# A change to a kernel

A Trainium2 kernel in Tile for eight cores. Each change is traced through the code before it is run; then its result is given, and at the end why.

## The inputs

From the reference program:

~~~python
kernel_name = 'mk_prb_d2_jaxref_r8_ee9512'
~~~

The reference program's inputs, by name, type and shape, before any split over the cores:

~~~text
L0_attn_x: bfloat16 [8, 512, 128]
L0_attn_kernel: bfloat16 [3, 16, 128, 64]
L0_attn_WO: bfloat16 [1, 1024, 128]
L0_ffn_W_r: bfloat16 [128, 128]
L0_ffn_W_k: bfloat16 [128, 128]
L0_ffn_W_v: bfloat16 [128, 128]
L0_ffn_mu_r: bfloat16 [128]
L0_ffn_mu_k: bfloat16 [128]
L1_attn_Wq: bfloat16 [256, 128]
L1_attn_Wk: bfloat16 [256, 128]
L1_attn_Wv: bfloat16 [128, 128]
L1_attn_Wo: bfloat16 [128, 128]
L1_attn_gamma: bfloat16 [16]
L1_attn_beta: bfloat16 [16]
L1_ffn_router_w: bfloat16 [8, 128]
L1_ffn_w1: bfloat16 [8, 128, 512]
L1_ffn_b1: bfloat16 [8, 512]
L1_ffn_w2: bfloat16 [8, 512, 128]
L1_ffn_b2: bfloat16 [8, 128]
~~~

## The kernel

This version passes the check below.

~~~python
import concourse.bass as bass
import concourse.tile as tile
from concourse import mybir
from concourse.masks import make_identity
F32 = mybir.dt.float32
BF = mybir.dt.bfloat16
I32 = mybir.dt.int32
ALU = mybir.AluOpType
ACT = mybir.ActivationFunctionType
AX = mybir.AxisListType
ET = mybir.EngineType
S = 512
C = 128
H0 = 16
D0 = 64
E = 8
HID = 512
CAP = 129
ROUNDS = 7
GUARD = 40.0
FORCE_SAFE = False
def input_shard_spec():
    return {"L0_attn_x": (("core_a", "core_b", "hbm"), None, None)}
class Plan:
    def __init__(self, slots, start, given):
        self.ops, self.slots, self.start, self.given = [], dict(slots), dict(start), dict(given)
    def op(self, eng, dur, fn, needs=(), gives=(), alloc=None, frees=None):
        self.ops.append(dict(eng=eng, dur=dur, fn=fn, needs=tuple(needs), gives=tuple(gives), alloc=alloc, frees=frees, i=len(self.ops)))
    def run(self):
        ops = self.ops
        maker = {t: o for o in ops for t in o["gives"]}
        users = {}
        for o in ops:
            for t in o["needs"]:
                assert t in maker or t in self.given, t
                users.setdefault(t, []).append(o)
        prio = {}
        def rank(o):
            if o["i"] not in prio:
                prio[o["i"]] = o["dur"] + max([rank(u) + 0.2 for t in o["gives"] for u in users.get(t, [])], default=0.0)
            return prio[o["i"]]
        for o in ops:
            rank(o)
        done = {t: (v, None) for t, v in self.given.items()}
        free = dict(self.start)
        avail = {c: [0.0] * n for c, n in self.slots.items()}
        held = {}
        users_ = {}
        for o in ops:
            users_[o["frees"]] = users_.get(o["frees"], 0) + 1
        left = list(ops)
        order = []
        while left:
            best = None
            for o in left:
                if any(t not in done for t in o["needs"]):
                    continue
                t0 = free[o["eng"]]
                for t in o["needs"]:
                    w, e = done[t]
                    t0 = max(t0, w + (0.13 if e == o["eng"] else 0.2))
                if o["alloc"]:
                    a = avail[o["alloc"][0]]
                    if not a:
                        continue
                    t0 = max(t0, min(a))
                key = (round(t0, 1), -prio[o["i"]], o["i"])
                if best is None or key < best[0]:
                    best = (key, t0, o)
            assert best is not None, [o["gives"] for o in left]
            _, t0, o = best
            left.remove(o)
            end = t0 + o["dur"]
            free[o["eng"]] = end
            if o["alloc"]:
                a = avail[o["alloc"][0]]
                a.remove(min(a))
                held[o["alloc"][1]] = o["alloc"][0]
            if o["frees"]:
                users_[o["frees"]] -= 1
                if not users_[o["frees"]]:
                    avail[held.pop(o["frees"])].append(end + 0.2)
            for t in o["gives"]:
                done[t] = (end, o["eng"])
            order.append((t0, o["i"], o))
        order.sort(key=lambda x: x[:2])
        return [o for _, _, o in order]
def kernel(tc, ins, outs):
    nc = tc.nc
    out = outs[0]
    x_in = ins["L0_attn_x"]
    V, A, T, G = nc.vector, nc.scalar, nc.tensor, nc.gpsimd
    with (
        tc.sbuf_pool(name="const", bufs=1) as cp,
        tc.sbuf_pool(name="work", bufs=2) as wp,
        tc.psum_pool(name="psA", bufs=2) as psA,
        tc.psum_pool(name="psM", bufs=4) as psM,
    ):
        def mm():
            return psM.tile([128, 512], F32, name="mm", tag="mm")
        def mmb():
            return psM.tile([128, 512], BF, name="mmb", tag="mm")
        def big():
            return psA.tile([128, 2, 512], F32, name="sc", tag="sc")
        def flat(ap):
            return ap.rearrange("p a b -> p (a b)")
        def col(i, base=0):
            lo_ = base + 256 * (i // 2) + i % 2
            return slice(lo_, lo_ + 255, 2)
        def paired(ap):
            return ap.rearrange("c (h p t) -> c h t p", h=2, t=2)
        x_sb = cp.tile([128, 4, C], BF, name="x_sb")
        ker = ins["L0_attn_kernel"]
        wq = cp.tile([128, H0, D0], BF, name="wq")
        wk = cp.tile([128, H0, D0], BF, name="wk")
        wv = cp.tile([128, H0, D0], BF, name="wv")
        kv = [ker[i].rearrange("h m d -> m h d") for i in range(3)]
        HG = 4
        nc.sync.dma_start(out=x_sb[:].rearrange("p (h t) c -> p h (t c)", h=2), in_=x_in[0].rearrange("(h p t) c -> p h (t c)", h=2, t=2))
        nc.scalar.dma_start(out=wq[:, 0:HG], in_=kv[0][:, 0:HG])
        nc.sync.dma_start(out=wk[:, 0:HG], in_=kv[1][:, 0:HG])
        nc.scalar.dma_start(out=wq[:, HG:], in_=kv[0][:, HG:])
        nc.sync.dma_start(out=wk[:, HG:], in_=kv[1][:, HG:])
        nc.sync.dma_start(out=wv[:, 0:8], in_=kv[2][:, 0:8])
        nc.sync.dma_start(out=wv[:, 8:16], in_=kv[2][:, 8:16])
        wsm = cp.tile([128, 3, C], BF, name="wsm")
        for i, n in enumerate(["L0_ffn_W_r", "L0_ffn_W_k", "L0_ffn_W_v"]):
            nc.sync.dma_start(out=wsm[:, i, :], in_=ins[n][:, :])
        rows = cp.tile([1, 2 * C + 32], BF, name="rows")
        wo0 = cp.tile([128, 8, C], BF, name="wo0")
        wo_v = ins["L0_attn_WO"][0].rearrange("(d j hh) m -> hh d j m", j=8, hh=2)
        for hh in range(2):
            nc.sync.dma_start(out=wo0[64 * hh:64 * hh + 64, :, :], in_=wo_v[hh])
        w1qk = cp.tile([128, 4, C], BF, name="w1qk")
        nc.sync.dma_start(out=w1qk[:, 0:2, :], in_=ins["L1_attn_Wq"].rearrange("(i p) c -> p i c", p=128))
        nc.sync.dma_start(out=w1qk[:, 2:4, :], in_=ins["L1_attn_Wk"].rearrange("(i p) c -> p i c", p=128))
        w1vo = cp.tile([128, 2, C], BF, name="w1vo")
        nc.sync.dma_start(out=w1vo[:, 0, :], in_=ins["L1_attn_Wv"][:, :])
        nc.sync.dma_start(out=w1vo[:, 1, :], in_=ins["L1_attn_Wo"][:, :])
        rw = cp.tile([E, C], BF, name="rw")
        nc.sync.dma_start(out=rw[:], in_=ins["L1_ffn_router_w"][:, :])
        w1 = cp.tile([128, E, HID], BF, name="w1")
        hT = cp.tile([128, E, 4, S], BF, name="hT")
        w1b = hT[:].rearrange("p e k s -> p (e k s)")[:, 0:E * HID].rearrange("p (e h) -> p e h", e=E)
        w1_v = ins["L1_ffn_w1"].rearrange("e d h -> d e h")
        nc.sync.dma_start(out=w1[:], in_=w1_v)
        nc.sync.dma_start(out=w1b, in_=w1_v[127:128].to_broadcast([128, E, HID]))
        w2 = cp.tile([128, E, 4, C], BF, name="w2")
        nc.sync.dma_start(out=w2[:], in_=ins["L1_ffn_w2"].rearrange("e (k p) d -> p e k d", p=128))
        b2p = cp.tile([128, C], BF, name="b2p")
        ms = tc.manual_schedule(engines={ET.PE, ET.Activation, ET.DVE, ET.Pool})
        ms.__enter__()
        ident = cp.tile([128, 128], BF, name="ident")
        nhalf = cp.tile([128, 4], F32, name="nhalf")
        dum = cp.tile([1, 1], F32, name="dum")
        onesf = cp.tile([128, 128], F32, name="onesf")
        xnT = cp.tile([128, S + 2], BF, name="xnT")
        ones1 = cp.tile([1, 1], BF, name="ones1")
        identf = cp.tile([128, 128], F32, name="identf")
        bd = cp.tile([128, 8, 16], BF, name="bd")
        bdf = flat(bd[:])
        cent = cp.tile([128, 128], BF, name="cent")
        par = cp.tile([128, 2], F32, name="par")
        wide = cp.tile([128, 8], F32, name="wide")
        jst = cp.tile([128, ROUNDS], F32, name="jst")
        jv = cp.tile([128, 1], F32, name="jv")
        ii = cp.tile([128, 1], I32, name="ii")
        m127 = cp.tile([128, 2], F32, name="m127")
        G.iota(ii[:], pattern=[[0, 1]], base=0, channel_multiplier=1)
        G.memset(bd[:], 1.0)
        G.affine_select(out=bd[:], in_=bd[:], pattern=[[-16, 8], [0, 16]], compare_op=ALU.is_ge, fill=0.0, base=0, channel_multiplier=1)
        G.affine_select(out=bd[:], in_=bd[:], pattern=[[16, 8], [0, 16]], compare_op=ALU.is_ge, fill=0.0, base=15, channel_multiplier=-1)
        make_identity(nc, ident[:])
        G.memset(nhalf[:], -0.5)
        G.memset(onesf[:], 1.0)
        G.memset(dum[:], 0.0)
        G.memset(xnT[:, 0:2], 0.0)
        V.tensor_scalar(out=ii[:], in0=ii[:], scalar1=15, scalar2=None, op0=ALU.bitwise_and)
        V.tensor_copy(out=jv[:], in_=ii[:])
        V.tensor_scalar(out=jv[:], in0=jv[:], scalar1=1.0, scalar2=None, op0=ALU.add)
        for r in range(ROUNDS):
            V.tensor_scalar(out=jst[:, r:r + 1], in0=jv[:], scalar1=float(16.0 ** -(r + 1)), scalar2=None, op0=ALU.mult)
        V.tensor_copy(out=wide[:], in_=bd[:, :, 0])
        for o in range(2):
            V.tensor_reduce(out=par[:, o:o + 1], in_=wide[:, o:8:2], axis=AX.X, op=ALU.add)
        V.scalar_tensor_tensor(out=cent[:], in0=bdf, scalar=-1.0 / 16, in1=ident[:], op0=ALU.mult, op1=ALU.add)
        ssq = cp.tile([128, 2, 2], F32, name="ssq")
        safe = cp.tile([128, 3], F32, name="safe")
        lim = -1.0 if FORCE_SAFE else 2.0 * GUARD * 65536.0 / 128.0
        def sumsq(grp):
            hs = slice(0, HG) if grp == 0 else slice(HG, H0)
            n = (HG if grp == 0 else H0 - HG) * D0
            for i, w in enumerate([wq, wk]):
                junk = wp.tile([128, 1024], BF, name="junk", tag="junk")
                A.activation(out=junk[:, 0:n], in_=flat(w[:, hs]), func=ACT.Square, accum_out=ssq[:, grp, i:i + 1])
        def guard(grp):
            p = mm()
            for i in range(2):
                T.matmul(p[:, 0:1], lhsT=onesf[:], rhs=ssq[:, grp, i:i + 1], start=(i == 0), stop=(i == 1))
            V.tensor_scalar(out=safe[:, grp:grp + 1], in0=p[:, 0:1], scalar1=lim, scalar2=None, op0=ALU.is_lt)
        def both():
            V.tensor_tensor(out=safe[:, 2:3], in0=safe[:, 0:1], in1=safe[:, 1:2], op=ALU.mult)
        sumsq(0)
        def ln_stats(src, n, pow_now=True):
            st = wp.tile([128, 4, 6], F32, name="st")
            mv = wp.tile([128, 4, 2], F32, name="mv")
            for t in range(n):
                V.bn_stats(out=st[:, t, :], in_=src[t])
            for t in range(n):
                V.bn_aggr(out=mv[:, t, :], in_=st[:, t, :])
            ve = wp.tile([128, 4], F32, name="ve")
            V.tensor_scalar(out=ve[:, 0:n], in0=mv[:, 0:n, 1], scalar1=1e-5, scalar2=None, op0=ALU.add)
            rs = wp.tile([128, 4], F32, name="rs")
            if not pow_now:
                return mv, rs, ve
            G.tensor_tensor(out=rs[:, 0:n], in0=ve[:, 0:n], in1=nhalf[:, 0:n], op=ALU.pow)
            return mv, rs
        def ln_apply(src, n, mv, rs, xn):
            for t in range(n):
                V.tensor_scalar(out=xn[:, t, :], in0=src[t], scalar1=mv[:, t, 0:1], scalar2=rs[:, t:t + 1], op0=ALU.subtract, op1=ALU.mult)
        wqs = cp.tile([128, H0, D0], BF, name="wqs")
        def fold_q(eng, grp, hs):
            eng.tensor_scalar(out=flat(wqs[:, hs]), in0=flat(wq[:, hs]), scalar1=safe[:, grp:grp + 1], scalar2=None, op0=ALU.mult)
        src0 = [x_sb[:, t, :] for t in range(4)]
        ln0 = [ln_stats(src0[2 * h:2 * h + 2], 2) for h in range(2)]
        xn = cp.tile([128, 4, C], BF, name="xn0")
        ln_apply(src0[0:2], 2, *ln0[0], xn[:, 0:2])
        guard(0)
        fold_q(V, 0, slice(0, HG))
        ln_apply(src0[2:4], 2, *ln0[1], xn[:, 2:4])
        nc.gpsimd.dma_start(out=rows[:, 0:C], in_=ins["L0_ffn_mu_r"][None, :])
        nc.gpsimd.dma_start(out=rows[:, C:2 * C], in_=ins["L0_ffn_mu_k"][None, :])
        nc.gpsimd.dma_start(out=rows[:, 2 * C:2 * C + 16], in_=ins["L1_attn_gamma"][None, :])
        nc.gpsimd.dma_start(out=rows[:, 2 * C + 16:2 * C + 32], in_=ins["L1_attn_beta"][None, :])
        sumsq(1)
        for h in range(2):
            tp = mmb()
            for t in range(2):
                T.transpose(tp[:, 128 * t:128 * t + 128], xn[:, 2 * h + t, :], ident[:])
            V.tensor_copy(out=xnT[:, 2 + 256 * h:258 + 256 * h].rearrange("c (p t) -> c t p", t=2), in_=tp[:, 0:256].rearrange("c (t p) -> c t p", t=2))
        xcur = xnT[:, 2:2 + S]
        SC = 1.0 / (D0 * D0 * H0)
        v_sb = cp.tile([128, 4, H0, D0 + 1], BF, name="v_sb")
        G.memset(v_sb[:, :, :, D0:D0 + 1], 1.0)
        qT = cp.tile([128, 8, S], BF, name="qT")
        kT = cp.tile([128, 8, S], BF, name="kT")
        attnT = cp.tile([128, 8, S], BF, name="attnT")
        pend = []
        later = []
        def projq(j):
            p = mm()
            T.matmul(p[:], lhsT=flat(wqs[:, 2 * j:2 * j + 2, :]), rhs=xcur, start=True, stop=True)
            pend.append(lambda: V.tensor_copy(out=qT[:, j, :], in_=p[:]))
        def projk(j):
            p = mm()
            T.matmul(p[:], lhsT=flat(wk[:, 2 * j:2 * j + 2, :]), rhs=xcur, start=True, stop=True)
            pend.append(lambda: V.tensor_copy(out=kT[:, j, :], in_=p[:]))
        def projv(half, kt):
            p = mm()
            T.matmul(p[:], lhsT=xnT[:, 2 + 128 * kt:2 + 128 * kt + 128], rhs=flat(wv[:, 8 * half:8 * half + 8, :]), start=True, stop=True)
            pend.append(lambda: V.tensor_copy(out=v_sb[:, kt, 8 * half:8 * half + 8, 0:D0], in_=p[:].rearrange("p (a b) -> p a b", a=8)))
        def copies():
            while pend:
                pend.pop(0)()
        units = [(j, h) for j in range(4) for h in range(2)] + [(j, 0) for j in range(4, 8)] + [(j, 1) for j in range(4, 8)]
        eTs, aps, scs = {}, {}, {}
        def score(u, c):
            j, half = units[u]
            sc = big()
            for w in range(2):
                kt = 2 * c + w
                for hh in range(2):
                    lo = 64 * hh
                    T.matmul(sc[:, hh, 256 * w:256 * w + 256], lhsT=kT[lo:lo + 64, j, 128 * kt:128 * kt + 128], rhs=qT[lo:lo + 64, j, 256 * half:256 * half + 256], start=True, stop=True)
            scs[u, c] = sc
        def expo(u, c):
            if c == 0:
                eTs[u] = wp.tile([128, 2, 2, 512], BF, name="eT", tag="eT", bufs=3)
            A.activation(out=eTs[u][:, c], in_=scs.pop((u, c))[:], func=ACT.Exp, scale=SC)
        xt = {}
        def av_pe(u):
            j, half = units[u]
            eT = eTs.pop(u)
            a = mm()
            xt[u] = a
            for hh in range(2):
                for qt in range(2):
                    o = 65 * (2 * hh + qt)
                    for kt in range(4):
                        lo = 256 * (kt % 2) + 128 * qt
                        T.matmul(a[:, o:o + 65], lhsT=eT[:, kt // 2, hh, lo:lo + 128], rhs=v_sb[:, kt, 2 * j + hh, :], start=(kt == 0), stop=(kt == 3))
        def av_norm(u):
            av4 = xt[u][:, 0:260].rearrange("p (h q c) -> p h q c", h=2, q=2)
            rec = wp.tile([128, 2, 2], F32, name="rec", tag="rec")
            V.reciprocal(out=rec[:], in_=av4[:, :, :, D0])
            ap = wp.tile([128, 2, 2 * D0], BF, name="ap", tag="ap", bufs=3)
            V.tensor_tensor(out=ap[:].rearrange("p q (h d) -> p h q d", h=2), in0=av4[:, :, :, 0:D0], in1=rec[:].unsqueeze(3).to_broadcast([128, 2, 2, D0]), op=ALU.mult)
            aps[u] = ap
        tps = {}
        def tp_pe(u):
            ap = aps.pop(u)
            t_ = mmb()[:, 0:256]
            for q in range(2):
                T.transpose(t_[:, 128 * q:128 * q + 128], ap[:, q, :], ident[:])
            tps[u] = t_
        def tp_copy(u):
            j, half = units[u]
            V.tensor_copy(out=attnT[:, j, 256 * half:256 * half + 256], in_=tps.pop(u))
        xr = cp.tile([128, 4, C], F32, name="xr")
        v1 = cp.tile([128, 4, 16, 9], BF, name="v1")
        wos = cp.tile([128, 8, C], BF, name="wos")
        def fold_o():
            G.tensor_scalar(out=flat(wos[:]), in0=flat(wo0[:]), scalar1=safe[:, 2:3], scalar2=None, op0=ALU.mult)
        def pool_consts():
            G.memset(ones1[:], 1.0)
            G.tensor_copy(out=xr[:], in_=x_sb[:])
            make_identity(nc, identf[:])
            G.memset(m127[:], 1.0)
            G.affine_select(out=m127[:, 0:1], in_=m127[:, 0:1], pattern=[[0, 1]], compare_op=ALU.is_ge, fill=0.0, base=126, channel_multiplier=-1)
            G.affine_select(out=m127[:, 1:2], in_=m127[:, 1:2], pattern=[[0, 1]], compare_op=ALU.is_ge, fill=0.0, base=-127, channel_multiplier=1)
            G.memset(v1[:, :, :, 8:9], 1.0)
            G.memset(b2p[:], 0.0)
            for e in range(E):
                nc.gpsimd.dma_start(out=b2p[16 * e:16 * e + 1, :], in_=ins["L1_ffn_b2"][e:e + 1, :])
            for e in range(E):
                G.tensor_tensor(out=w1[:, e, :], in0=w1[:, e, :], in1=w1b[:, e, :], op=ALU.subtract)
            nc.gpsimd.dma_start(out=w1[127:128, :, :], in_=ins["L1_ffn_b1"][None, :, :])
            for w in (w1qk, w1vo[:, 0:1, :], rw[:].unsqueeze(1)):
                p_, a_, c_ = w.shape
                G.tensor_tensor(out=w[:, :, :], in0=w[:, :, :], in1=w[:, :, C - 1:C].to_broadcast([p_, a_, c_]), op=ALU.subtract)
        cols = cp.tile([128, 4], F32, name="cols")
        grow = cp.tile([1, 2, 8, 16], BF, name="grow")
        gb = cp.tile([128, 2, 2], F32, name="gb")
        om = cp.tile([128, 2], F32, name="om")
        mur, muk, gam, bet = (cols[:, i:i + 1] for i in range(4))
        def columns():
            for i in range(2):
                V.tensor_copy(out=grow[:, i], in_=rows[:, 2 * C + 16 * i:2 * C + 16 * i + 16].unsqueeze(1).to_broadcast([1, 8, 16]))
            p = mm()
            for i, r in enumerate([rows[:, 0:C], rows[:, C:2 * C], flat(grow[:, 0]), flat(grow[:, 1])]):
                T.matmul(p[:, i:i + 1], lhsT=r, rhs=ones1[:], start=True, stop=True)
            V.tensor_copy(out=cols[:], in_=p[:, 0:4])
            for o in range(2):
                V.tensor_scalar(out=gb[:, o, :], in0=cols[:, 2:4], scalar1=par[:, o:o + 1], scalar2=None, op0=ALU.mult)
            V.tensor_scalar(out=om[:], in0=cols[:, 0:2], scalar1=-1.0, scalar2=1.0, op0=ALU.mult, op1=ALU.add)
        wrT = cp.tile([128, 2, C], BF, name="wrT")
        wkT = cp.tile([128, 2, C], BF, name="wkT")
        wvT = cp.tile([128, C], BF, name="wvT")
        def ffn_weights():
            t_ = mmb()
            for i in range(3):
                T.transpose(t_[:, 128 * i:128 * i + 128], wsm[:, i, :], ident[:])
            for i, (mu, w) in enumerate([(mur, wrT), (muk, wkT)]):
                V.tensor_scalar(out=w[:, 0, :], in0=t_[:, 128 * i:128 * i + 128], scalar1=mu, scalar2=None, op0=ALU.mult)
                V.tensor_scalar(out=w[:, 1, :], in0=t_[:, 128 * i:128 * i + 128], scalar1=om[:, i:i + 1], scalar2=None, op0=ALU.mult)
            V.tensor_scalar(out=wvT[:], in0=t_[:, 256:384], scalar1=0.5, scalar2=None, op0=ALU.mult)
        th = cp.tile([128, 512], F32, name="th")
        kr = cp.tile([128, 512], BF, name="kr")
        ka = cp.tile([128, 512], BF, name="ka")
        resid = cp.tile([128, 512], F32, name="resid")
        def ffn_r():
            zp = mm()
            for t in range(4):
                T.matmul(zp[:, 128 * t:128 * t + 128], lhsT=xnT[:, col(t, 2)], rhs=wrT[:, 0, :], start=True, stop=False)
                T.matmul(zp[:, 128 * t:128 * t + 128], lhsT=xnT[:, col(t, 1)], rhs=wrT[:, 1, :], start=False, stop=True)
            later.append(lambda: A.activation(out=th[:], in_=zp[:], func=ACT.Tanh, scale=0.5))
        def ffn_k():
            kp = mm()
            T.matmul(kp[:], lhsT=wkT[:, 0, :], rhs=xcur, start=True, stop=False)
            T.matmul(kp[:], lhsT=wkT[:, 1, :], rhs=xnT[:, 1:1 + S], start=False, stop=True)
            V.tensor_scalar(out=kr[:], in0=kp[:], scalar1=0.0, scalar2=None, op0=ALU.max)
            G.tensor_tensor(out=ka[:], in0=kr[:], in1=kr[:], op=ALU.mult)
        def ffn_v():
            vp = mm()
            for t in range(4):
                T.matmul(vp[:, 128 * t:128 * t + 128], lhsT=ka[:, col(t)], rhs=wvT[:], start=True, stop=True)
            V.scalar_tensor_tensor(out=resid[:], in0=th[:], scalar=1.0, in1=vp[:], op0=ALU.add, op1=ALU.mult)
        w1qkT = cp.tile([128, 4 * C], BF, name="w1qkT")
        wvo = cp.tile([128, 264], BF, name="wvo")
        def l1_weights_a():
            p = mm()
            for i in range(4):
                T.matmul(p[:, 128 * i:128 * i + 128], lhsT=w1qk[:, i, :], rhs=cent[:], start=True, stop=True)
            V.tensor_copy(out=w1qkT[:], in_=p[:])
        def l1_weights_b():
            t_ = mmb()
            for i in range(2):
                T.transpose(t_[:, 128 * i:128 * i + 128], w1vo[:, i, :], ident[:])
            T.transpose(t_[:, 256:264], rw[:], ident[0:8, 0:8])
            V.tensor_copy(out=wvo[:], in_=t_[:, 0:264])
        flag = cp.tile([1, 1], I32, name="flag")
        def set_flag():
            V.tensor_scalar(out=flag[:], in0=safe[0:1, 2:3], scalar1=-1.0, scalar2=1.0, op0=ALU.mult, op1=ALU.add)
        def fallback(fv):
            wqf = wq[:].rearrange("p a b -> p (a b)")
            wkf = wk[:].rearrange("p a b -> p (a b)")
            wof = wo0[:].rearrange("p a b -> p (a b)")
            xrf = xr[:].rearrange("p a b -> p (a b)")
            with tc.If(fv == 1, preferred_fallthrough_block=False):
                xp = wp.tile([128, 2, 2, 128], BF, name="xp", bufs=1)
                V.tensor_copy(out=xp[:], in_=paired(xcur))
                p = mm()
                pb = p[:].bitcast(BF)
                with tc.For_i(0, 8 * 128, 128) as woff, tc.For_i(0, S, 128) as toff:
                    ws = wp.tile([128, 4, 128], BF, name="ws", bufs=1)
                    for i, w in enumerate([wqf, wkf, wof]):
                        V.tensor_copy(out=ws[:, i, :], in_=w[:, bass.ds(woff, 128)])
                    xs = wp.tile([128, 128], BF, name="xs", bufs=1)
                    V.tensor_copy(out=xs[:], in_=xp[:].rearrange("c h t p -> c (h t p)")[:, bass.ds(toff, 128)])
                    vs = wp.tile([128, 4, 2 * (D0 + 1)], BF, name="vs", bufs=1)
                    V.tensor_copy(out=vs[:], in_=v_sb[:].rearrange("p k h c -> p k (h c)")[:, :, bass.ds((woff // 128) * (2 * (D0 + 1)), 2 * (D0 + 1))])
                    T.matmul(p[:], lhsT=ws[:, 1, :], rhs=xcur, start=True, stop=True)
                    ks = wp.tile([128, S], BF, name="ks", bufs=1)
                    V.tensor_copy(out=ks[:], in_=p[:])
                    T.matmul(p[:, 0:128], lhsT=ws[:, 0, :], rhs=xs[:], start=True, stop=True)
                    qs = wp.tile([128, 128], BF, name="qs", bufs=1)
                    V.tensor_copy(out=qs[:], in_=p[:, 0:128])
                    aps_ = wp.tile([128, 2 * D0], BF, name="aps", bufs=1)
                    for hh in range(2):
                        lo_ = 64 * hh
                        T.matmul(p[:], lhsT=qs[lo_:lo_ + 64, :], rhs=ks[lo_:lo_ + 64, :], start=True, stop=True)
                        mx = wp.tile([128, 1], F32, name="mx", bufs=1)
                        V.tensor_reduce(out=mx[:], in_=p[:], axis=AX.X, op=ALU.max)
                        V.tensor_scalar(out=mx[:], in0=mx[:], scalar1=-SC, scalar2=None, op0=ALU.mult)
                        pe = wp.tile([128, S], BF, name="pe", bufs=1)
                        A.activation(out=pe[:], in_=p[:], func=ACT.Exp, scale=SC, bias=mx[:])
                        for kt in range(4):
                            T.transpose(pb[:, 128 * kt:128 * kt + 128], pe[:, 128 * kt:128 * kt + 128], ident[:])
                        pT = wp.tile([128, S], BF, name="pT", bufs=1)
                        V.tensor_copy(out=pT[:], in_=pb[:, 0:512])
                        for kt in range(4):
                            T.matmul(p[:, 0:65], lhsT=pT[:, 128 * kt:128 * kt + 128], rhs=vs[:, kt, 65 * hh:65 * hh + 65], start=(kt == 0), stop=(kt == 3))
                        rec = wp.tile([128, 1], F32, name="recs", bufs=1)
                        V.reciprocal(out=rec[:], in_=p[:, 64:65])
                        V.tensor_scalar(out=aps_[:, lo_:lo_ + 64], in0=p[:, 0:64], scalar1=rec[:], scalar2=None, op0=ALU.mult)
                    T.transpose(pb[:, 0:128], aps_[:], ident[:])
                    aT = wp.tile([128, 128], BF, name="aT", bufs=1)
                    V.tensor_copy(out=aT[:], in_=pb[:, 0:128])
                    T.matmul(p[:, 0:128], lhsT=aT[:], rhs=ws[:, 2, :], start=True, stop=True)
                    V.tensor_tensor(out=xrf[:, bass.ds(toff, 128)], in0=xrf[:, bass.ds(toff, 128)], in1=p[:, 0:128], op=ALU.add)
        x1 = cp.tile([128, 4, C], F32, name="x1")
        x2o = cp.tile([128, S], BF, name="x2o")
        xn2 = cp.tile([128, 4, C], BF, name="xn2")
        pr = cp.tile([128, S], F32, name="pr")
        qn = cp.tile([128, 2, 2, S], BF, name="qn")
        kn = cp.tile([128, 2, S], BF, name="kn")
        yat = cp.tile([128, 4, 128], BF, name="yat")
        yT = cp.tile([128, S], BF, name="yT")
        lnst = {}
        def cs(h):
            return slice(256 * h, 256 * h + 256)
        def base(h):
            G.tensor_tensor(out=flat(xr[:, 2 * h:2 * h + 2]), in0=resid[:, cs(h)], in1=flat(xr[:, 2 * h:2 * h + 2]), op=ALU.add)
        wop = {}
        def wo_mm(h, js):
            if h not in wop:
                wop[h] = mm()
            op = wop[h]
            for t in range(2):
                for j in js:
                    T.matmul(op[:, 128 * t:128 * t + 128], lhsT=attnT[:, j, col(2 * h + t)], rhs=wos[:, j, :], start=(j == 0 and t == 0), stop=(j == 7 and t == 1))
        def wo_add(h):
            V.tensor_tensor(out=flat(x1[:, 2 * h:2 * h + 2]), in0=flat(xr[:, 2 * h:2 * h + 2]), in1=wop[h][:, 0:256], op=ALU.add)
            lnst[h] = ln_stats([x1[:, 2 * h + t, :] for t in range(2)], 2, pow_now=h == 0)
        def l1_norm(h):
            ln_apply([x1[:, 2 * h + t, :] for t in range(2)], 2, *lnst[h][:2], xn2[:, 2 * h:2 * h + 2])
        def ln_pow(h):
            _, rs, ve = lnst[h]
            G.tensor_tensor(out=rs[:, 0:2], in0=ve[:, 0:2], in1=nhalf[:, 0:2], op=ALU.pow)
        def x2_pe(h):
            t_ = mmb()
            for t in range(2):
                T.transpose(t_[:, 128 * t:128 * t + 128], xn2[:, 2 * h + t, :], ident[:])
            return t_
        def x2_dve(h, t_):
            tv = t_[:, 0:256].rearrange("c (t p) -> c t p", t=2)
            V.tensor_scalar(out=x2o[:, cs(h)].rearrange("c (p t) -> c t p", t=2), in0=tv, scalar1=m127[:, 0:1], scalar2=m127[:, 1:2], op0=ALU.mult, op1=ALU.add)
        lgs = []
        def router_pe():
            lp = mm()
            for t in range(4):
                T.matmul(lp[:, 8 * t:8 * t + 8], lhsT=x2o[:, 128 * t:128 * t + 128], rhs=wvo[:, 256:264], start=True, stop=True)
            return lp
        def router_max(lp):
            lpv = lp[:, 0:32].rearrange("p (t e) -> p t e", t=4)
            mx4 = wp.tile([128, 4], F32, name="mx4")
            V.tensor_reduce(out=mx4[:], in_=lpv, axis=AX.X, op=ALU.max)
            lg = wp.tile([128, 4, E], F32, name="lg")
            V.tensor_tensor(out=lg[:], in0=lpv, in1=mx4[:].unsqueeze(2).to_broadcast([128, 4, E]), op=ALU.subtract)
            lgs.append(lg)
        def router_tanh():
            A.activation(out=lgs[0][:], in_=lgs[0][:], func=ACT.Tanh, scale=0.5)
        def l1_router2():
            lg = lgs[0]
            rd = wp.tile([128, 4, E], F32, name="rd")
            V.tensor_scalar(out=rd[:], in0=lg[:], scalar1=-1.0, scalar2=1.0, op0=ALU.mult, op1=ALU.add)
            V.reciprocal(out=rd[:], in_=rd[:])
            V.scalar_tensor_tensor(out=lg[:], in0=lg[:], scalar=1.0, in1=rd[:], op0=ALU.add, op1=ALU.mult)
            sm = wp.tile([128, 4], F32, name="sm")
            V.tensor_reduce(out=sm[:], in_=lg[:], axis=AX.X, op=ALU.add)
            V.reciprocal(out=sm[:], in_=sm[:])
            prb = wp.tile([128, 4, E, 16], F32, name="prb")
            V.tensor_tensor(out=prb[:], in0=lg[:].unsqueeze(3).to_broadcast([128, 4, E, 16]), in1=sm[:].unsqueeze(2).unsqueeze(3).to_broadcast([128, 4, E, 16]), op=ALU.mult)
            lgs.append(prb)
        def pr_pe():
            prb = lgs[1]
            pp = mm()
            for t in range(4):
                T.transpose(pp[:, 128 * t:128 * t + 128], flat(prb[:, t]), identf[:])
            return pp
        qsq = cp.tile([128, 2, 2, 512], BF, name="qsq")
        qkn = cp.tile([128, 2, 2, 512], BF, name="qkn")
        va = cp.tile([128, 2, 64], F32, name="va")
        yy = cp.tile([128, 2, 64], F32, name="yy")
        t1 = cp.tile([128, 2, 64], F32, name="t1")
        def qk_pe(h, t):
            p = mm()
            c0 = 256 * h + 128 * t
            T.matmul(p[:], lhsT=x2o[:, c0:c0 + 128], rhs=w1qkT[:], start=True, stop=True)
            return p
        def qk_sq(h, t, p):
            A.activation(out=qsq[:, h, t], in_=p[:], func=ACT.Square, scale=0.25)
        def qk_red(h, t):
            V.tensor_reduce(out=va[:, h, 32 * t:32 * t + 32], in_=qsq[:, h, t].rearrange("p (g f) -> p g f", f=16), axis=AX.X, op=ALU.add)
        def qk_seed(h):
            V.tensor_scalar(out=va[:, h], in0=va[:, h], scalar1=1e-5, scalar2=None, op0=ALU.add)
            V.tensor_scalar(out=t1[:, h].bitcast(I32), in0=va[:, h].bitcast(I32), scalar1=1, scalar2=None, op0=ALU.arith_shift_right)
        def qk_newton(h):
            y_, t_, v_ = yy[:, h], t1[:, h], va[:, h]
            G.tensor_scalar(out=y_.bitcast(I32), in0=t_.bitcast(I32), scalar1=-1.0, scalar2=float(0x5F3759DF), op0=ALU.mult, op1=ALU.add)
            for _ in range(2):
                G.tensor_tensor(out=t_, in0=y_, in1=y_, op=ALU.mult)
                G.tensor_tensor(out=t_, in0=t_, in1=v_, op=ALU.mult)
                G.tensor_scalar(out=t_, in0=t_, scalar1=-0.5, scalar2=1.5, op0=ALU.mult, op1=ALU.add)
                G.tensor_tensor(out=y_, in0=y_, in1=t_, op=ALU.mult)
        def qk_norm(h, t, p):
            V.tensor_tensor(out=qkn[:, h, t].rearrange("p (g f) -> p g f", f=16), in0=p[:].rearrange("p (g f) -> p g f", f=16), in1=yy[:, h, 32 * t:32 * t + 32].unsqueeze(2).to_broadcast([128, 32, 16]), op=ALU.mult)
        def qk_tr(h, z):
            t_ = mmb()
            tv = t_[:].rearrange("p (i t c) -> p i t c", i=2, t=2)
            for i in range(2):
                for t in range(2):
                    T.transpose(tv[:, i, t, :], qkn[:, h, t, 256 * z + 128 * i:256 * z + 128 * i + 128], ident[:])
            return t_
        def qk_aff(h, z, t_):
            tf = t_[:].rearrange("p (i c) -> p i c", i=2)
            if z == 0:
                for o in range(2):
                    V.tensor_scalar(out=qn[:, :, o, cs(h)], in0=tf, scalar1=gb[:, o, 0:1], scalar2=gb[:, o, 1:2], op0=ALU.mult, op1=ALU.add)
            else:
                V.tensor_scalar(out=kn[:, :, cs(h)], in0=tf, scalar1=gam, scalar2=bet, op0=ALU.mult, op1=ALU.add)
        def v_pe(h):
            p = mm()
            for t in range(2):
                T.matmul(p[:, 128 * t:128 * t + 128], lhsT=x2o[:, 256 * h + 128 * t:256 * h + 128 * t + 128], rhs=wvo[:, 0:128], start=True, stop=True)
            return p
        def v_dve(h, p):
            V.tensor_copy(out=v1[:, 2 * h:2 * h + 2, :, 0:8], in_=p[:, 0:256].rearrange("p (t n d) -> p t n d", t=2, n=16))
        def expert_pe(e, h):
            p = big()
            pv = p[:].rearrange("p a (b c) -> p (a b) c", b=2)
            for k in range(4):
                T.matmul(pv[:, k, :], lhsT=w1[:, e, 128 * k:128 * k + 128], rhs=x2o[:, cs(h)], start=True, stop=True)
            return pv
        def expert_act(e, h, pv):
            A.activation(out=hT[:, e, :, cs(h)], in_=pv, func=ACT.Gelu)
        sqs = {}
        def sq_pe(h, hf, gp, kind):
            t0 = 2 * h
            if kind == "d":
                n, blocks = 256, [(0, t0, t0, 1), (128, t0 + 1, t0 + 1, 1)]
            elif kind == "l":
                n, blocks = 128, [(0, t0, t0 + 1, 1)]
            else:
                n, blocks = 256, [(0, kind, t0, 2)]
            p = big()
            for o in range(2):
                for col, st, q0, nq in blocks:
                    for w in range(2):
                        r0 = 32 * (2 * gp + w)
                        T.matmul(p[:, w, o * n + col:o * n + col + 128 * nq], lhsT=kn[r0:r0 + 32, hf, 128 * st:128 * st + 128], rhs=qn[r0:r0 + 32, hf, o, 128 * q0:128 * (q0 + nq)], start=True, stop=True)
            return p
        def sq_act(h, hf, gp, kind, p):
            n = 128 if kind == "l" else 256
            if kind in (0, 1):
                i = 2 * (2 * hf + gp)
                s_ = (qT, kT)[kind][:, i:i + 2, :].rearrange("p a (b c) -> p a b c", b=2)
            else:
                s_ = wp.tile([128, 2, 2, n], BF, name="s%s" % kind, tag="s%s" % kind, bufs=8)[:]
            A.activation(out=s_.rearrange("p a b c -> p a (b c)"), in_=p[:, :, 0:2 * n], func=ACT.Square, scale=0.25)
            sqs[h, hf, gp, kind] = s_
        def sq_mask(h, hf, gp):
            sv = sqs[h, hf, gp, "d"].rearrange("p a b (t c) -> p (a b t) c", c=128)
            G.affine_select(out=sv, in_=sv, pattern=[[0, 8], [1, 128]], compare_op=ALU.is_ge, fill=0.0, base=0, channel_multiplier=-1)
        def sqav(h, hf, gp, a):
            t0 = 2 * h
            d, l_ = sqs[h, hf, gp, "d"], sqs[h, hf, gp, "l"]
            for w in range(2):
                for o in range(2):
                    hd = 8 * hf + 2 * (2 * gp + w) + o
                    for t in range(2):
                        for st in range(t0 + t + 1):
                            if st < t0:
                                l = sqs[h, hf, gp, st][:, w, o, 128 * t:128 * t + 128]
                            elif st == t0 + t:
                                l = d[:, w, o, 128 * t:128 * t + 128]
                            else:
                                l = l_[:, w, o, :]
                            T.matmul(a[:, t, hd, :], lhsT=l, rhs=v1[:, st, hd, :], start=(st == 0), stop=(st == t0 + t))
        def avtile():
            return mm()[:, 0:288].rearrange("p (t n c) -> p t n c", t=2, n=16)
        def attn_norm(h, a):
            den = wp.tile([128, 2, 16], F32, name="den")
            V.tensor_scalar(out=den[:], in0=a[:, :, :, 8], scalar1=1e-5, scalar2=None, op0=ALU.add)
            V.reciprocal(out=den[:], in_=den[:])
            V.tensor_tensor(out=yat[:, 2 * h:2 * h + 2].rearrange("p t (n d) -> p t n d", d=8), in0=a[:, :, :, 0:8], in1=den[:].unsqueeze(3).to_broadcast([128, 2, 16, 8]), op=ALU.mult)
        def yt_pe(h):
            t_ = mmb()
            for t in range(2):
                T.transpose(t_[:, 128 * t:128 * t + 128], yat[:, 2 * h + t], ident[:])
            return t_
        def yt_dve(h, t_):
            V.tensor_copy(out=yT[:, cs(h)], in_=t_[:, 0:256])
        lo = cp.tile([128, 1], F32, name="lo")
        thr = cp.tile([128, 1], F32, name="thr")
        cmpj = cp.tile([128, S], BF, name="cmpj")
        def search_cmp(r):
            t_ = jst[:, 0:1] if r == 0 else thr[:]
            cnt = wp.tile([128, 1], F32, name="cnt")
            V.tensor_scalar(out=cmpj[:], in0=pr[:], scalar1=t_, scalar2=0.0, op0=ALU.is_ge, op1=ALU.add, accum_out=cnt[:])
            ind = wp.tile([128, 1], BF, name="ind", bufs=ROUNDS)
            V.tensor_scalar(out=ind[:], in0=cnt[:], scalar1=float(CAP) - 0.5, scalar2=float(16.0 ** -(r + 1)), op0=ALU.is_ge, op1=ALU.mult)
            return ind
        def search_pe(r, n, inds):
            for i in range(r + 1):
                T.matmul(n[:, r:r + 1], lhsT=bdf, rhs=inds[i][:], start=(i == 0), stop=(i == r))
        def search_upd(r, n):
            if r + 1 < ROUNDS:
                V.tensor_tensor(out=thr[:], in0=n[:, r:r + 1], in1=jst[:, r + 1:r + 2], op=ALU.add)
            else:
                V.tensor_copy(out=lo[:], in_=n[:, r:r + 1])
        gT = cp.tile([128, S], BF, name="gT")
        gt = cp.tile([128, 4, E], F32, name="gt")
        def gates_g():
            V.scalar_tensor_tensor(out=gT[:], in0=pr[:], scalar=lo[:], in1=pr[:], op0=ALU.is_ge, op1=ALU.mult)
        def gates_pe():
            t_ = mmb()
            for t in range(4):
                T.transpose(t_[:, 128 * t:128 * t + 128], gT[:, col(t)], ident[:])
            return t_
        def gates_dve(t_):
            V.tensor_copy(out=gt[:], in_=t_[:].rearrange("p (t e j) -> p t e j", t=4, e=8)[:, :, :, 0])
        mine = cp.tile([128, 4, C], BF, name="mine")
        def ao_pe(h):
            p = mm()
            for t in range(2):
                T.matmul(p[:, 128 * t:128 * t + 128], lhsT=yT[:, col(2 * h + t)], rhs=wvo[:, 128:256], start=True, stop=False)
                T.matmul(p[:, 128 * t:128 * t + 128], lhsT=gT[:, col(2 * h + t)], rhs=b2p[:], start=False, stop=True)
            return p
        def ao_dve(h, p):
            x1h = flat(x1[:, 2 * h:2 * h + 2])
            V.tensor_tensor(out=x1h, in0=p[:, 0:256], in1=x1h, op=ALU.add)
        def y_pe(h, e):
            p = mm()
            for t in range(2):
                for k in range(4):
                    T.matmul(p[:, 128 * t:128 * t + 128], lhsT=hT[:, e, k, col(2 * h + t)], rhs=w2[:, e, k, :], start=(k == 0), stop=(k == 3))
            return p
        def y_dve(h, e, p):
            for t in range(2):
                dst = mine if e == E - 1 else x1
                V.scalar_tensor_tensor(out=dst[:, 2 * h + t, :], in0=p[:, 128 * t:128 * t + 128], scalar=gt[:, 2 * h + t, e:e + 1], in1=x1[:, 2 * h + t, :], op0=ALU.mult, op1=ALU.add)
        every = [cp.tile([128, 8, 2 * C], BF, name="every%d" % h) for h in range(2)]
        def gather(h, parts, eng):
            ov = out.rearrange("r (h p t) c -> h p r (t c)", h=2, t=2)[h]
            n = 128 // parts
            with tc.collective(replica_groups=[list(range(8))], shared_outs=[every[h][:]], sems=parts) as cc:
                sems = cc.sems
                for i in range(parts):
                    dst = every[h][n * i:n * i + n]
                    cc.remote_dma_broadcast_einops(dst, flat(mine[n * i:n * i + n, 2 * h:2 * h + 2]), remote_sem=sems[i], repeat="R p f -> S p R f")
                for i in range(parts):
                    cc.wait_inc(sems[i], 16, acquire=[every[h][n * i:n * i + n]])
            for p0 in range(0, 128, n):
                for r in range(0, 8, 4):
                    eng(r).dma_start(out=ov[p0:p0 + n, r:r + 4], in_=every[h][p0:p0 + n, r:r + 4])
        def proj0(h):
            ts = slice(256 * h, 256 * h + 256)
            for w, dst, copy in ((wqs, qT, V.tensor_copy), (wk, kT, A.copy)):
                p = mm()
                T.matmul(p[:, 0:256], lhsT=flat(w[:, 0:2, :]), rhs=xcur[:, ts], start=True, stop=True)
                copy(out=dst[:, 0, ts], in_=p[:, 0:256])
        proj0(0)
        proj0(1)
        score(0, 0)
        score(0, 1)
        projq(1)
        projk(1)
        copies()
        score(1, 0)
        for kt in range(2):
            projv(0, kt)
        copies()
        def guard1():
            guard(1)
            both()
            set_flag()
            fold_q(V, 1, slice(HG, 8))
            fold_q(G, 1, slice(8, H0))
            pool_consts()
        def q(j):
            return lambda: projq(j)
        def k(j):
            return lambda: projk(j)
        def v(kt):
            return lambda: projv(1, kt)
        fills = {
            0: [lambda: score(1, 1)],
            2: [q(2), k(2)],
            3: [v(0), columns],
            4: [q(3), k(3)],
            5: [q(4), v(1), v(2)],
            6: [k(4), q(5)],
            7: [k(5), v(3)],
            8: [q(6), k(6)],
            9: [q(7), k(7)],
            10: [ffn_weights, fold_o],
            11: [ffn_r, ffn_k],
            12: [ffn_v, lambda: base(0), lambda: base(1), lambda: wo_mm(0, range(0, 3))],
            13: [l1_weights_a, lambda: wo_mm(0, range(3, 7))],
            14: [l1_weights_b],
        }
        for u in range(16):
            if u == 11:
                fv = nc.values_load(flag[0:1, 0:1], min_val=0, max_val=1)
                fallback(fv)
            expo(u, 0)
            if u > 2:
                score(u, 1)
            expo(u, 1)
            while later:
                later.pop()()
            if u == 14:
                wo_mm(0, range(7, 8))
                wo_add(0)
            if u == 1:
                score(2, 0)
                projv(0, 2)
                projv(0, 3)
                copies()
                score(2, 1)
                guard1()
            if u == 2:
                score(3, 0)
            if u == 15:
                break
            if u > 0:
                av_pe(u - 1)
            if u > 2 and u + 1 < 16:
                score(u + 1, 0)
            if u >= 12:
                tp_pe(u - 2)
                tp_copy(u - 2)
            for f in fills.get(u, []):
                f()
            if 2 <= u < 12:
                tp_pe(u - 2)
            if u >= 1:
                av_norm(u - 1)
            copies()
            if 2 <= u < 12:
                tp_copy(u - 2)
        A.activation(out=dum[:], in_=dum[:], func=ACT.Gelu)
        P = Plan(
            slots={"mm": 4, "big": 2},
            start={"PE": 0.3, "ACT": 2.8, "DVE": 0.1, "POOL": 0.9},
            given={"exp14": 0.0, "exp15": 1.44, "ap13": 0.0, "rs0": 0.9},
        )
        st = {}
        def pe(dur, fn, **k):
            P.op("PE", dur, fn, **k)
        def act(dur, fn, **k):
            P.op("ACT", dur, fn, **k)
        def dve(dur, fn, **k):
            P.op("DVE", dur, fn, **k)
        def pool(dur, fn, **k):
            P.op("POOL", dur, fn, **k)
        def put(key, fn):
            def f():
                st[key] = fn()
            return f
        dve(0.52, lambda: l1_norm(0), needs=["rs0"], gives=["xn2_0"])
        for h in range(2):
            pe(0.13, put(("x2", h), lambda h=h: x2_pe(h)), needs=["xn2_%d" % h], gives=["x2p%d" % h], alloc=("mm", "x2%d" % h))
            dve(0.45, lambda h=h: x2_dve(h, st["x2", h]), needs=["x2p%d" % h], gives=["x2o%d" % h], frees="x2%d" % h)
        for u in (14, 15):
            pe(0.53, lambda u=u: av_pe(u), needs=["exp%d" % u], gives=["avp%d" % u], alloc=("mm", "av%d" % u))
            dve(0.56, lambda u=u: av_norm(u), needs=["avp%d" % u], gives=["ap%d" % u], frees="av%d" % u)
        for u in (13, 14, 15):
            pe(0.13, lambda u=u: tp_pe(u), needs=["ap%d" % u], gives=["tpp%d" % u], alloc=("mm", "tp%d" % u))
            dve(0.2, lambda u=u: tp_copy(u), needs=["tpp%d" % u], gives=["at%d" % u], frees="tp%d" % u)
        pe(0.95, lambda: wo_mm(1, range(7)), needs=["at13", "at14"], gives=["woa"], alloc=("mm", "wo"))
        pe(0.15, lambda: wo_mm(1, range(7, 8)), needs=["woa", "at15"], gives=["wob"])
        dve(1.27, lambda: wo_add(1), needs=["wob"], gives=["st1"], frees="wo")
        pool(0.66, lambda: ln_pow(1), needs=["st1"], gives=["rs1"])
        dve(0.52, lambda: l1_norm(1), needs=["rs1"], gives=["xn2_1"])
        pe(0.1, put("lp", lambda: router_pe()), needs=["x2o0", "x2o1"], gives=["lpp"], alloc=("mm", "lp"))
        dve(0.35, lambda: router_max(st["lp"]), needs=["lpp"], gives=["lg"], frees="lp")
        act(0.12, lambda: router_tanh(), needs=["lg"], gives=["tnh"])
        dve(1.89, lambda: l1_router2(), needs=["tnh"], gives=["prb"])
        pe(0.6, put("pp", lambda: pr_pe()), needs=["prb"], gives=["ppp"], alloc=("mm", "pp"))
        dve(0.6, lambda: V.tensor_copy(out=pr[:], in_=st["pp"][:]), needs=["ppp"], gives=["thr0"], frees="pp")
        for r in range(ROUNDS):
            dve(0.86, put(("ind", r), lambda r=r: search_cmp(r)), needs=["thr%d" % r], gives=["ind%d" % r])
            def sp(r=r):
                if r == 0:
                    st["n"] = mm()
                search_pe(r, st["n"], [st["ind", i] for i in range(r + 1)])
            pe(0.05, sp, needs=["ind%d" % r], gives=["n%d" % r], alloc=("mm", "n") if r == 0 else None)
            dve(0.1, lambda r=r: search_upd(r, st["n"]), needs=["n%d" % r], gives=["thr%d" % (r + 1)], frees="n" if r == ROUNDS - 1 else None)
        dve(0.66, lambda: gates_g(), needs=["thr%d" % ROUNDS], gives=["gT"])
        pe(0.3, put("gp", lambda: gates_pe()), needs=["gT"], gives=["gtp"], alloc=("mm", "gp"))
        dve(0.1, lambda: gates_dve(st["gp"]), needs=["gtp"], gives=["gt"], frees="gp")
        for h in range(2):
            for t in range(2):
                pe(0.27, put(("qk", h, t), lambda h=h, t=t: qk_pe(h, t)), needs=["x2o%d" % h], gives=["qkp%d%d" % (h, t)], alloc=("mm", "qk%d%d" % (h, t)))
                act(0.48, lambda h=h, t=t: qk_sq(h, t, st["qk", h, t]), needs=["qkp%d%d" % (h, t)], gives=["sq%d%d" % (h, t)])
                dve(0.6, lambda h=h, t=t: qk_red(h, t), needs=["sq%d%d" % (h, t)], gives=["va%d%d" % (h, t)])
            dve(0.33, lambda h=h: qk_seed(h), needs=["va%d0" % h, "va%d1" % h], gives=["seed%d" % h])
            pool(3.1, lambda h=h: qk_newton(h), needs=["seed%d" % h], gives=["yy%d" % h])
            for t in range(2):
                dve(0.6, lambda h=h, t=t: qk_norm(h, t, st["qk", h, t]), needs=["yy%d" % h], gives=["qkn%d%d" % (h, t)], frees="qk%d%d" % (h, t))
            for z in range(2):
                pe(0.3, put(("qo", h, z), lambda h=h, z=z: qk_tr(h, z)), needs=["qkn%d0" % h, "qkn%d1" % h], gives=["qop%d%d" % (h, z)], alloc=("mm", "qo%d%d" % (h, z)))
                dve(0.92 if z == 0 else 0.46, lambda h=h, z=z: qk_aff(h, z, st["qo", h, z]), needs=["qop%d%d" % (h, z)], gives=["qo%d%d" % (h, z)], frees="qo%d%d" % (h, z))
            pe(0.15, put(("v", h), lambda h=h: v_pe(h)), needs=["x2o%d" % h], gives=["vp%d" % h], alloc=("mm", "v%d" % h))
            dve(0.33, lambda h=h: v_dve(h, st["v", h]), needs=["vp%d" % h], gives=["v%d" % h], frees="v%d" % h)
        for h in range(2):
            for e in range(E):
                k_ = "%d_%d" % (h, e)
                pe(0.52, put(("g", h, e), lambda h=h, e=e: expert_pe(e, h)), needs=["x2o%d" % h], gives=["gp" + k_], alloc=("big", "g" + k_))
                act(0.91, lambda h=h, e=e: expert_act(e, h, st["g", h, e]), needs=["gp" + k_], gives=["ge" + k_], frees="g" + k_)
        blocks = [(hf, gp) for hf in range(2) for gp in range(2)]
        for h in range(2):
            kinds = ["d"] + list(range(2 * h)) + ["l"]
            for i, b in enumerate(blocks):
                kd = ["qo%d0" % h, "qo%d1" % h] + (["qo01"] if h else [])
                if h:
                    kd.append("sqav0_%d" % i)
                for kind in kinds:
                    n_ = "%d_%d_%s" % (h, i, kind)
                    pe(0.18 if kind == "l" else 0.3, put(("s", h, b, kind), lambda h=h, b=b, kind=kind: sq_pe(h, *b, kind)), needs=kd if kind in ("d", "l") or h == 0 else kd, gives=["sp" + n_], alloc=("big", "s" + n_))
                    act(0.48 if kind == "l" else 0.91, lambda h=h, b=b, kind=kind: sq_act(h, *b, kind, st["s", h, b, kind]), needs=["sp" + n_], gives=["sa" + n_], frees="s" + n_)
                pool(1.04, lambda h=h, b=b: sq_mask(h, *b), needs=["sa%d_%d_d" % (h, i)], gives=["sm%d_%d" % (h, i)])
                def av_f(h=h, b=b, i=i):
                    if i == 0:
                        st["a", h] = avtile()
                    sqav(h, *b, st["a", h])
                pe(0.4 if h == 0 else 0.72, av_f, needs=["sm%d_%d" % (h, i), "v0", "v%d" % h] + ["sa%d_%d_%s" % (h, i, k) for k in kinds] + (["sqav%d_%d" % (h, i - 1)] if i else []), gives=["sqav%d_%d" % (h, i)], alloc=("mm", "a%d" % h) if i == 0 else None)
            dve(0.97, lambda h=h: attn_norm(h, st["a", h]), needs=["sqav%d_3" % h], gives=["yat%d" % h], frees="a%d" % h)
            pe(0.2, put(("yt", h), lambda h=h: yt_pe(h)), needs=["yat%d" % h], gives=["ytp%d" % h], alloc=("mm", "yt%d" % h))
            dve(0.2, lambda h=h: yt_dve(h, st["yt", h]), needs=["ytp%d" % h], gives=["yT%d" % h], frees="yt%d" % h)
            pe(0.3, put(("ao", h), lambda h=h: ao_pe(h)), needs=["yT%d" % h, "gT"], gives=["aop%d" % h], alloc=("mm", "ao%d" % h))
            dve(0.34, lambda h=h: ao_dve(h, st["ao", h]), needs=["aop%d" % h], gives=["ao%d" % h], frees="ao%d" % h)
            for e in range(E):
                k_ = "%d_%d" % (h, e)
                pe(0.55, put(("y", h, e), lambda h=h, e=e: y_pe(h, e)), needs=["ge" + k_, "gt"], gives=["yp" + k_], alloc=("mm", "y" + k_))
                dve(0.53, lambda h=h, e=e: y_dve(h, e, st["y", h, e]), needs=["yp" + k_] + (["ao%d" % h] + ["y%d_%d" % (h, q_) for q_ in range(E - 1)] if e == E - 1 else []), gives=["y" + k_], frees="y" + k_)
        pool(3.0, lambda: gather(0, 1, lambda r: nc.sync), needs=["y0_7"], gives=["out0"])
        import json as _j
        _run = P.run()
        for o in P.ops:
            print("OPX " + _j.dumps(dict((k, o[k]) for k in ("i", "eng", "dur", "needs", "gives", "alloc", "frees"))))
        print("CFG " + _j.dumps(dict(slots=P.slots, start=P.start, given=P.given)))
        for o in _run:
            i0 = nc.next_id()
            o["fn"]()
            print("OPT %d %d %d" % (o["i"], i0, nc.next_id()))
        gather(1, 2, lambda r: nc.gpsimd if r else nc.sync)
        ms.__exit__(None, None, None)
~~~

## The check

Each version is built for the chip and then run in the instruction-level simulator with its race detector on. The run must end, and the outputs must be finite and agree with the reference within bounds. A version can fail by a data race, a semaphore race, a deadlock, NaN or inf, wrong values, a read of memory that it has not written, or a refusal by the build. The simulator fills memory that was never written with NaN and refuses most reads of bytes that still belong to an earlier tile. Tile gives a tile its slot at its first write; tiles of one tag take their slots in the order in which the code first writes them, while other ready work may be reordered; a deadlock over slots is found when the kernel is built.

## Change 1, to the kernel above

~~~diff
--- before.py
+++ after.py
@@ -717,17 +717,17 @@
         fills = {
             0: [lambda: score(1, 1)],
             2: [q(2), k(2)],
-            3: [v(0), columns],
-            4: [q(3), k(3)],
-            5: [q(4), v(1), v(2)],
+            3: [q(3)],
+            4: [k(3), v(0)],
+            5: [q(4), v(1)],
             6: [k(4), q(5)],
-            7: [k(5), v(3)],
-            8: [q(6), k(6)],
-            9: [q(7), k(7)],
-            10: [ffn_weights, fold_o],
-            11: [ffn_r, ffn_k],
-            12: [ffn_v, lambda: base(0), lambda: base(1), lambda: wo_mm(0, range(0, 3))],
-            13: [l1_weights_a, lambda: wo_mm(0, range(3, 7))],
+            7: [k(5), v(2)],
+            8: [v(3), q(6)],
+            9: [k(6), q(7)],
+            10: [k(7), columns, fold_o],
+            11: [ffn_weights, ffn_r],
+            12: [ffn_k, lambda: wo_mm(0, range(0, 3))],
+            13: [ffn_v, lambda: base(0), lambda: base(1), l1_weights_a, lambda: wo_mm(0, range(3, 7))],
             14: [l1_weights_b],
         }
         for u in range(16):
~~~

### Trace

1. The diff has one hunk, in the dictionary `fills`.
 - Trip 3: loses `v(0), columns`, gains `q(3)`. Touches `qT[:, 3]`.
 - Trip 4: `q(3), k(3)` becomes `k(3), v(0)`. Touches `kT[:, 3]` and `v_sb[:, 0, 8:16]`.
 - Trips 5 and 7: `v(1)` stays in trip 5, and `v(2)` goes to trip 7 beside `k(5)`. Trip 6 is untouched.
 - Trip 8: `v(3), q(6)`. Trip 9: `k(6), q(7)`. Trip 10: `k(7), columns, fold_o`. Touches `kT[:, 6]`, `qT[:, 7]`, `kT[:, 7]`, `cols`, `gb`, `om`, `wos`.
 - Trips 11 to 13: `ffn_weights, ffn_r`; then `ffn_k` and `wo_mm(0, range(0, 3))`; then `ffn_v`, both `base` calls, `l1_weights_a` and `wo_mm(0, range(3, 7))`.
 - All the PSUM tiles these calls make are of tag "mm" (four slots). No shape changes and no semaphore is written by hand.

2. Order inside a trip u, from the loop body: `expo(u, 0)`, then `if u > 2: score(u, 1)`, `expo(u, 1)`, the `later` list, `av_pe(u - 1)`, then `if u > 2 and u + 1 < 16: score(u + 1, 0)`, then for u >= 12 `tp_pe` and `tp_copy`, then `for f in fills.get(u, [])`, then `av_norm`, and `copies()` last. A projection put in fill u therefore reaches `qT` or `kT` only at the `copies()` of trip u, which follows `score(u + 1, 0)` in the code.

3. The deadline per head pair j. `units` is (0,0),(0,1),(1,0),(1,1),(2,0),(2,1),(3,0),(3,1), then (4,0)..(7,0), then (4,1)..(7,1). The first score of pair j is `score(2j, 0)` for j = 2, 3 and `score(4 + j, 0)` for j = 4..7. It is issued in trip 2j - 1 or 3 + j, so both projections must be in a fill of trip 2j - 2 or 2 + j, or earlier.

4. First trips. Does pair 2 hold? Its deadline is fill 2, and `2: [q(2), k(2)]` is unchanged. Pair 3: the deadline is fill 4; `q(3)` is in 3 and `k(3)` in 4, with `copies()` ending trip 4 before `score(6, 0)` in trip 5. Both are in time.

5. Middle trips. Pair 4: deadline 6, with `q(4)` in 5 and `k(4)` in 6. Pair 5: deadline 7, with `q(5)` in 6 and `k(5)` in 7. `score(9, 0)` in trip 8 finds both written.

6. Pair 6: the deadline is fill 8. `q(6)` is in fill 8, but `k(6)` is now in fill 9. In trip 9 `score(u + 1, 0)` is `score(10, 0)` with `units[10]` = (6, 0). It issues matmuls with `lhsT=kT[lo:lo + 64, j, 128 * kt:128 * kt + 128]`, that is `kT[0:64, 6, 0:128]` and its neighbours for kt = 0, 1 and both halves of the partitions. Only afterwards does the fill run `projk(6)`, whose `V.tensor_copy(out=kT[:, j, :], in_=p[:])` is appended to `pend` and emitted by `copies()` at the end of trip 9.

7. Could anything else have written `kT[:, 6]` by then? `proj0` writes `dst[:, 0, ts]`, so only pair 0. `projk(1)` to `projk(5)` write indices 1 to 5. `sq_act` writes `(qT, kT)[kind][:, i:i + 2, :]`, but runs in the plan after the loop. `fallback` comes in trip 11 and does not touch `kT`. No memset covers `kT`. `kT` comes from the pool `const` with `bufs=1` under its own name, so no earlier round of that tile left key data there.

8. Could ordering rescue it? The matmul reads in program order before the copy writes, so the only dependency Tile can record between the two is write-after-read: the copy waits for the matmul. PE, Activation, DVE and Pool are also under `tc.manual_schedule`. No edge makes the score wait for a projection traced later. The read happens first on every schedule.

9. Pair 7: the deadline is fill 9. `q(7)` is in 9, but `k(7)` is in 10. `score(11, 0)` in trip 10 reads `kT[:, 7, 0:256]`, which is written at the end of trip 10. This is the same fault a trip later. `score(10, 1)` in trip 10 and `score(11, 1)` in trip 11 read kt = 2, 3 after their copies, so half the keys would be good.

10. The moved values. Does half 1 of `v_sb` arrive before its reader? Heads 8 and up are first read by `av_pe(8)` in trip 9, since `units[8]` is (4, 0). `v(0)`, `v(1)`, `v(2)` and `v(3)` are in fills 4, 5, 7 and 8, each with its copy in the same trip. `fallback` in trip 11 reads `v_sb` later still. This one closes with `8: [v(3), q(6)]`.

11. The moved columns and weights. `columns` reads `ones1`, set in `pool_consts` under `guard1` in trip 1. It writes `cols` and `om` in trip 10, ahead of `ffn_weights` in trip 11, which reads `mur`, `muk` and `om`. `ffn_r` follows `ffn_weights` in the same list and reads `wrT` after it. `th` is produced from `later` in trip 12 and read by `ffn_v` in trip 13. `ka` is made in trip 12 and read in trip 13. `gb`, `gam` and `bet` are read only in the plan.

12. The moved residual. `base(0)` in trip 13 writes `xr` before `wo_add(0)` in trip 14 reads it, and after `fallback` in trip 11. `wo_mm(0, range(3, 7))` reads `attnT[:, 6]` for half 0, from unit 10, whose `tp_copy(10)` stands in trip 12. All are closed by program order.

13. The forecast. The earliest fault is in trip 9: the four matmuls of `score(10, 0)` read `kT[:, 6, 0:256]`, which nothing has written, on every schedule. Nothing of another tile's data is needed for this to fail. The unwritten read comes before any symptom of the simulator's NaN fill. Pair 7 repeats it in trip 10. The expected failure is a read of never-written memory, with NaN as the neighbouring way for it to be reported.

Verdict before the run: it reads memory that it has not written, or goes out of bounds (chance of passing: 3 in 100).

### Result

The version read memory that it had not written, or went out of bounds.

~~~text
concourse.bass_interp.WorkerFailure: Worker process crashed during simulation: 1 (exit code 1), 2 (exit code 1), 3 (exit code 1), 4 (exit code 1), 5 (exit code 1), 6 (exit code 1), 7 (exit code 1), 8 (exit code 1)
Worker 1 raised RuntimeError: Attempt to read data for sbuf tensor kT_239 (id: 53) accessed memory that's uninitialized
(The other workers' errors are in this exception's `raised`, and on stderr.)
~~~

## Trying a fix

Steps 6 and 9 found this: `kT_239` (id 53) is `kT`, read at pair 6 in trip 9 and pair 7 in trip 10 before `copies()`. The message names no index. `k(6)` must move to fill 8 and `k(7)` to fill 9; the other moves can stay.

~~~diff
--- before.py
+++ after.py
@@ -723,7 +723,7 @@
             6: [k(4), q(5)],
             7: [k(5), v(2)],
-            8: [v(3), q(6)],
-            9: [k(6), q(7)],
-            10: [k(7), columns, fold_o],
+            8: [v(3), q(6), k(6)],
+            9: [q(7), k(7)],
+            10: [columns, fold_o],
             11: [ffn_weights, ffn_r],
             12: [ffn_k, lambda: wo_mm(0, range(0, 3))],
~~~

Each key copy now ends the trip before its first score, so both reads find written data. The new risk is fill 8 with three projections: with `av_pe(7)` and `tp_pe(6)` that makes five "mm" tiles over four slots. The fifth waits only for `av_norm(7)`, which needs nothing from it, and trip 5 of the passing kernel had the same load. Steps 10 to 12 hold for the other moves, so a second fault is unlikely. Chance of passing: 93 in 100.

The patched version passed the check.

The run confirms that `k(6)` in fill 8 and `k(7)` in fill 9 suffice with the other moves kept; the patched version was not run on a chip. The patch cures the fault and adds no order beyond need. It gives up the later places of the two key projections and leaves three projections in fill 8. `v(3)` could stand in fill 3 instead, untested. Neither key move was tested alone.

## Why change 1 failed

The rule comes from the loop's order: a fill's copies are traced after that trip's `score(u + 1, 0)`, so both projections of pair 6 must be in fill 8 or earlier, and of pair 7 in fill 9 or earlier. An edge for a later copy can only hold it behind the read. Before the change, `8: [q(6), k(6)]` and `9: [q(7), k(7)]` kept this.

A chip would be harmed too: the code makes these matmuls use whatever bytes SBUF held, so the attention scores would be wrong (not run).

The trace in hindsight. Step 6 decided it; steps 3, 7, 8 and 9 support it and hold. Two side remarks are false. Step 2 puts `copies()` last in a trip, but in trips 2 to 11 `tp_copy(u - 2)` comes after it; the deadlines do not turn on it. The try's "Each key copy now ends the trip" slips the same way: `tp_copy(6)` and `tp_copy(7)` still follow those copies in trips 8 and 9. Step 11 says "`gb`, `gam` and `bet` are read only in the plan", but `columns` itself reads the bytes of `gam` and `bet`, `in0=cols[:, 2:4]`, to build `gb`. That read follows `V.tensor_copy(out=cols[:], in_=p[:, 0:4])`, so nothing fails. The failing run shows only that a `kT` read comes unwritten; it does not show step 9's pair 7 separately. The patched version mends both pairs and passes, so the other moves, steps 10 to 12, did no harm in the check.

To carry over. When projections are moved between trips of a hand-ordered software pipeline, list for each pair the trip of its first score, and check that both copies are traced before it, counting where the fills and `copies()` stand within the trip.
